# A change to a kernel

A Trainium2 kernel in raw Bass. Each change is traced through the code before it is run; then its result is given, and at the end why.

## The inputs

From the reference program:

~~~python
kernel_name = 'mk_recurrent_d1_jaxref_r4_7fe1a6'
~~~

The reference program's inputs, by name, type and shape:

~~~text
L0_attn_u: float32 [8, 1024, 256]
L0_attn_in_proj_w: float32 [1156, 256]
L0_attn_conv_w: float32 [640, 4]
L0_attn_conv_b: float32 [640]
L0_attn_dt_bias: float32 [4]
L0_attn_A_log: float32 [4]
L0_attn_D: float32 [4]
L0_attn_rms_w: float32 [512]
L0_attn_out_w: float32 [256, 512]
L0_ffn_gate_w: float32 [16, 256]
L0_ffn_w_gate: float32 [16, 256, 128]
L0_ffn_w_up: float32 [16, 256, 128]
L0_ffn_w_down: float32 [16, 128, 256]
L0_ffn_ws_gate: float32 [256, 128]
L0_ffn_ws_up: float32 [256, 128]
L0_ffn_ws_down: float32 [128, 256]
~~~

## The kernel

This version passes the check below. Parts that the changes do not touch are left out, as marked.

~~~python
from contextlib import ExitStack
import concourse.bass as bass
from concourse import mybir
F32 = mybir.dt.float32
F16 = mybir.dt.float16
I32 = mybir.dt.int32
U32 = mybir.dt.uint32
ACT = mybir.ActivationFunctionType
ALU = mybir.AluOpType
AX = mybir.AxisListType
P = 128
ds = bass.ds
def ge(eng, sem, value):
    if not isinstance(value, int) or value > 0:
        eng.wait_ge(sem, value)
def ge_apart(eng, passed, *waits):
    waits = [(sem, value if isinstance(value, int) else eng.to_reg(value)) for sem, value in waits]
    eng.wait_ge(passed, 1)
    for sem, value in waits:
# ... lines 20 to 24 left out
def reached(p, least):
    return not isinstance(p, int) or p >= least
def steps(eng, first, last, body, peel=2, period=2):
    head = -(-(first + peel) // period) * period
    for p in range(first, head):
        body(p, p % period)
    tail = last - (last - head) % period
    with eng.Fori(head // period, tail // period) as i:
        for q in range(period):
            body(period * i + q, q)
    for p in range(tail, last):
        body(p, p % period)
def bass_mixer_moe(nc, u, w_in, conv_w, conv_b, dt_bias, a_log, d_skip, rms_w, w_out,
                   gate_w, w_gate, w_up, w_down, ws_gate, ws_up, ws_down, out):
    BATCH, SEQ, DM = u.shape
    E, _, MF = w_gate.shape
    H = dt_bias.shape[0]
    DI = w_out.shape[0]
    NS = (w_in.shape[1] - 2 * DI - H) // 2
    TOK = BATCH * SEQ
    KC = DM // P
    NT = TOK // P
    GRP = 512
    NG = TOK // GRP
    TPG = GRP // P
    XB = DI // P
    NR = E + H
    NTILE = 2 * NT + E
# ... lines 53 to 56 left out
    HI, LO = 0, 1
    PARTS = ((HI, HI), (HI, LO), (LO, HI))
    WS = 64.0
# ... lines 60 to 64 left out
    tok_d = nc.dram_tensor("tok_d", [NTILE * P, 1], F32).ap()
# ... lines 66 to 69 left out
    def split_product(pe, to, weight, moving):
        for k in range(KC):
            for n, (cw, cx) in enumerate(PARTS):
                last = pe.matmul(to, weight(cw, k), moving(cx, k), start=(k == 0 and n == 0),
                                 stop=(k == KC - 1 and n == len(PARTS) - 1))
        return last
# ... lines 76 to 78 left out
    with outer:
        def keep(name, shape, dt=F32):
            return outer.enter_context(nc.sbuf_tensor(name, shape, dt))
        xnT = keep("xnT", [P, KC, 2, TOK], F16)
        win = keep("win", [P, 2, KC, CIN], F16)
        ident16 = keep("ident16", [P, P], F16)
        ident = keep("ident", [P, P])
        ones = keep("ones", [P, P])
        slot = keep("slot", [P, 2, NT], U32)
        wtop = keep("wtop", [P, 2, NT])
# ... lines 89 to 96 stand in the diff
            ps = lambda n, s: ctx.enter_context(nc.psum_tensor(n, s, F32))
            sem = lambda n: ctx.enter_context(nc.semaphore(n))
            w_raw = sb("w_raw", [P, KC, CIN + NR])
            w_rt = sb("w_rt", [P, 2, KC, NR], F16)
            xh4 = [sb(f"xh4_{q}", [P, TPG, 2, DM], F16) for q in range(2)]
# ... lines 102 to 114 left out
            w_here = sem("w_here")
# ... lines 116 to 126 left out
            hi_done = sem("hi_done")
            lo_done = sem("lo_done")
# ... lines 129 to 134 stand in the diff
            lgs_done = sem("lgs_done")
            lt_done = sem("lt_done")
# ... lines 137 to 139 left out
            def _(pool):
                pool.memset(ident[:], 0.0).then_inc(c_ident0, 1)
# ... lines 142 to 148 left out
                pool.tensor_copy(ident16[:], ident[:]).then_inc(c_ident16, 1)
# ... lines 150 to 155 left out
            def _(sp):
# ... lines 157 to 159 left out
                for k in range(KC):
                    sp.dma_start(w_raw[:, k, 0:CIN], w_in[k * P:(k + 1) * P, 0:CIN]).then_inc(w_here, 16)
                    sp.dma_start(w_raw[:, k, CIN:CIN + E], gate_w[k * P:(k + 1) * P, :]).then_inc(w_here, 16)
# ... lines 163 to 168 stand in the diff
                    if not isinstance(g, int) or g + UB < NG:
                        load(g + UB, r)
# ... lines 171 to 176 left out
                for q in range(2):
                    sp.wait_ge(xn_out[q], 16 * (NG // 2))
            @block.vector
            def _(dve):
                dve.memset(zeros[:], 0.0).then_inc(c_zero, 1)
                def low_weights():
                    dve.wait_ge(whi_done, 1)
                    dve.scalar_tensor_tensor(win[:, LO], w_raw[:, :, 0:CIN], WS, win[:, HI], ALU.mult, ALU.subtract)
                    dve.scalar_tensor_tensor(w_rt[:, LO], w_raw[:, :, CIN:], WS, w_rt[:, HI], ALU.mult,
                                             ALU.subtract).then_inc(wlo_done, 1)
# ... lines 187 to 210 left out
                def step(g, r, more=True):
# ... lines 212 to 214 left out
                    if isinstance(g, int) and g == 0:
                        low_weights()
                    if reached(g, 4):
                        logits_out(g - 4, r % 2)
# ... lines 219 to 224 stand in the diff
            def _(act):
                act.wait_ge(c_zero, 1)
                act.dma_start(tok_d.rearrange("(p r) o -> p (r o)", p=P), zeros[:]).then_inc(zeroed, 16)
# ... lines 228 to 231 left out
                def high_weights():
                    act.wait_ge(w_here, 16 * 3 * KC)
                    act.activation(win[:, HI], w_raw[:, :, 0:CIN], ACT.Copy, scale=WS)
                    act.activation(w_rt[:, HI], w_raw[:, :, CIN:], ACT.Copy, scale=WS).then_inc(whi_done, 1)
                def high(g, q):
# ... lines 237 to 239 left out
                    act.activation(xh4[q][:, :, HI, :], xn4[q][:], ACT.Copy).then_inc(hi_done, 1)
# ... lines 241 to 245 left out
                def logits_back(g, q):
                    act.wait_ge(lg_done, g + 1)
                    ge(act, lt_done, g - 1)
                    act.activation(lgs[q][:], ps_l[q][:], ACT.Copy, scale=1.0 / WS).then_inc(lgs_done, 1)
# ... lines 250 to 267 left out
            def _(pe):
# ... lines 269 to 302 left out
                turn_logits(NG - 1, 1)
        tokf = keep("tokf", [P, NT])
        with ExitStack() as ctx:
            sb = lambda n, s, d=F32: ctx.enter_context(nc.sbuf_tensor(n, s, d))
# ... lines 307 to 318 stand in the diff
            bmat = two("bmat", [NS, GRP])
            cmat = two("cmat", [NS, GRP])
            gate = two("gate", [P, H, P])
# ... lines 322 to 329 stand in the diff
            CL = two("CL", [NS, H, P])
            BL = two("BL", [P, H, NS])
            yg = sb("yg", [P, H, P])
# ... lines 333 to 340 stand in the diff
            score2, iota_e, hot0, hot1, tmp, cum = [big(i) for i in range(6)]
            hot = [hot0, hot1]
            spare = scratch[:, (NR + 6 * E) * NT:]
            best = spare[:, 0:2 * NT].rearrange("p (c j) -> p c j", c=2)
            pick, den, slot_f = [spare[:, (2 + i) * NT:(3 + i) * NT] for i in range(3)]
            before, count, tiles, tiles_in, offset, tiles_f = [
                spare[:, 5 * NT + i * E:5 * NT + (i + 1) * E] for i in range(6)]
            tiles_i = tiles_f.bitcast(I32)
            iota_t = spare[0:1, 5 * NT + 6 * E:5 * NT + 6 * E + NTILE]
            passed = scratch[0:1, 0:NTILE * E].rearrange("p (t e) -> p t e", e=E)
# ... lines 351 to 358 stand in the diff
            dtx, dta, dte, dts, dtq, dtp, dec = [t.rearrange("p (j h) -> p j h", h=H) for t in halves[0:7]]
# ... lines 360 to 362 left out
            ps_p = [ps(f"ps_p{q}", [P, GRP]) for q in range(2)]
            ps_x = ps("ps_x", [P, H, P])
            ps_bg = ps("ps_bg", [P, GRP])
            ps_y = ps("ps_y", [P, H, P])
# ... lines 367 to 375 stand in the diff
            abs_done = sem("abs_done")
# ... lines 377 to 381 left out
            decT_done = sem("decT_done")
# ... lines 383 to 388 stand in the diff
            counted = sem("counted")
            summed = sem("summed")
            counts_read = sem("counts_read")
            slots_done = sem("slots_done")
            routed = sem("routed")
# ... lines 394 to 403 stand in the diff
            conv_seq = sem("conv_seq")
            conv_done = sem("conv_done")
# ... lines 406 to 424 left out
            NB = XB + 1
# ... lines 426 to 431 stand in the diff
                return reached(n, 0)
            def chunks(p, k):
# ... lines 434 to 447 stand in the diff
                sp.wait_ge(dec_out, 32)
                def spread(table, n, rows):
                    return table[ds(n * H, H), :].rearrange("h t -> (h t)").partition_broadcast(rows)
# ... lines 451 to 457 left out
                                 ).then_inc(lin_here[q], 16)
# ... lines 459 to 474 stand in the diff
            def _(pool):
                pool.memset(cin[:, :, 0:3], 0.0).then_inc(consts, 1)
# ... lines 477 to 480 left out
                last.then_inc(eye_done, 1)
                pool.iota(iota_e, pattern=[[1, E], [0, NT]], base=-E, channel_multiplier=0,
                          allow_small_or_imprecise_dtypes=True).then_inc(c_iota, 1)
                pool.iota(iota_t, pattern=[[1, NTILE]], base=0, channel_multiplier=0,
# ... lines 485 to 491 stand in the diff
                pool.wait_ge(eye_done, 2)
                pool.wait_ge(c_iota, 3)
                def sum_squares(n):
                    pool.wait_ge(ysq_done, n + 1)
# ... lines 496 to 510 stand in the diff
                        q = k % 2
# ... lines 512 to 514 left out
                        pool.tensor_tensor(BL[q][:], L[:, :, P - 1:P].broadcast_to([P, H, NS]),
                                           btok[q][:].unsqueeze(1).broadcast_to([P, H, NS]),
                                           ALU.mult).then_inc(BL_done, 1)
                        pool.wait_ge(M_done, n + 1)
                        pool.tensor_tensor(M[q][:], M[q][:], eyeD[:], ALU.add).then_inc(MD_done, 1)
                        pool.wait_ge(silu_done, (XB + 2) * p)
                        pool.wait_ge(lin_here[q], 16 * before + 16)
                        ge(pool, y_done, n - 1)
                        pool.tensor_tensor(CL[q][:], lin[q][:],
                                           cmat_of[0](p)[:, k * P:(k + 1) * P].unsqueeze(1).broadcast_to([NS, H, P]),
# ... lines 525 to 560 stand in the diff
                    ge(act, conv_done, NB * (p - 1) + j + 1)
                    act.activation(cin[:, b, 3 + q * GRP:3 + (q + 1) * GRP], ps_p[turns_at(q, j)][:], ACT.Copy,
                                   scale=1.0 / WS)
                    ge(act, silu_done, (XB + 2) * p + j if j >= 2 else (XB + 2) * p - 1 + j)
                    act.activation(cacc[turns_at(q, j)][:], ps_p[turns_at(q, j)][:], ACT.Identity,
                                   bias=cb[:, b:b + 1], scale=cw3[:, b:b + 1]).then_inc(cin_done, 1)
                def silu(p, q, j):
# ... lines 568 to 570 left out
                    act.wait_ge(conv_done, NB * p + j + 1)
                    src = cacc[turns_at(q, j)]
                    if ORDER[j] < XB:
                        act.activation(xc[q][:, ORDER[j], :], src[:], ACT.Silu).then_inc(silu_done, 1)
                    else:
                        act.activation(bmat[q][:], src[0:NS, :], ACT.Silu).then_inc(silu_done, 1)
                        act.activation(cmat[q][:], src[NS:2 * NS, :], ACT.Silu).then_inc(silu_done, 1)
                def token_side(n, q):
# ... lines 579 to 581 left out
                    act.activation(btok[q][:], ps_bg[:, 0:NS], ACT.Copy).then_inc(btok_done, 1)
                    act.activation(xtok[q][:], ps_x[:], ACT.Copy).then_inc(xtok_done, 1)
                def gates(n, q):
                    act.wait_ge(z_done, n + 1)
                    ge(act, yg_done, n - 1)
                    act.activation(gate[q][:], ps_z[:], ACT.Tanh, scale=0.5 / WS).then_inc(gate_done, 1)
                def square(n):
                    act.wait_ge(yg_done, n + 1)
                    ge(act, o_done, n)
                    act.activation(ysq[:], ps_y[:], ACT.Square).then_inc(ysq_done, 1)
                def result(n, before, q):
# ... lines 593 to 595 left out
                    act.activation(sout[q][:], ps_o[:, 0:DM], ACT.Copy).then_inc(sout_done, 1)
                def step(p, q, proj=True, scan=True):
                    for k in range(4):
                        n, before = chunks(p, k)
# ... lines 600 to 608 left out
                        if not scan and k == 0:
                            act.wait_ge(abs_done, 1)
                            act.activation(dte, dta, ACT.Exp, scale=-1.0).then_inc(exp_done, 1)
                        if not scan and k == 1:
                            act.wait_ge(log_done, 1)
                            act.activation(dec, dta, ACT.Exp, scale=-1.0).then_inc(dec_done, 1)
                        if not scan and k == 2:
                            act.wait_ge(dec_turned, 1)
                            act.activation(decT, ps_s[:, 0:2, :], ACT.Copy).then_inc(decT_done, 1)
                        if proj:
                            for j in CBLK[k]:
# ... lines 620 to 641 stand in the diff
                    ins.then_inc(dve_seq, 1)
# ... lines 643 to 649 stand in the diff
                def step_size_out():
                    dve.wait_ge(exp_done, 1)
                    link(dve.tensor_scalar(dtp, dte, 2.0, None, ALU.add))
                    link(dve.reciprocal(dtp, dtp))
                    link(dve.tensor_tensor(dts, dte, dtp, ALU.mult))
                    link(dve.tensor_tensor(dtq, dts, dts, ALU.mult))
                    link(dve.tensor_scalar(dtp, dtq, 1.0 / 17, None, ALU.mult))
                    for c in (15, 13, 11, 9, 7, 5, 3):
                        link(dve.scalar_tensor_tensor(dtp, dtp, 1.0 / c, dtq, ALU.add, ALU.mult))
                    link(dve.scalar_tensor_tensor(dts, dtp, 1.0, dts, ALU.add, ALU.mult))
                    link(dve.tensor_scalar(dts, dts, 2.0, None, ALU.mult))
                    link(dve.scalar_tensor_tensor(dtx, dtx, 0.0, dts, ALU.max, ALU.add))
                    dve.wait_ge(rate_exp, 1)
                    dve.tensor_tensor(dta, dtx, arate[:].unsqueeze(1).broadcast_to(bc), ALU.mult
                                      ).then_inc(log_done, 1)
# ... lines 665 to 684 left out
                def count_choices():
# ... lines 686 to 690 left out
                    dve.tensor_tensor(count, cum[:, :, NT - 1], before, ALU.subtract).then_inc(counted, 1)
                    dve.wait_ge(counted, 1)
                    link(dve.tensor_tensor(cum, cum, tmp, ALU.subtract))
                def place_experts():
# ... lines 695 to 701 left out
                    dve.tensor_tensor(offset, offset, before, ALU.subtract).then_inc(counts_read, 1)
                    dve.wait_ge(counts_read, 1)
                    link(dve.tensor_tensor(cum, cum, offset.unsqueeze(2).broadcast_to([P, E, NT]), ALU.add))
                def place_tokens():
# ... lines 706 to 710 left out
                    dve.tensor_copy(slot[:, 1, :], slot_f).then_inc(slots_done, 1)
                def own_tiles():
# ... lines 713 to 717 left out
                    dve.tensor_copy(tile_expert[:], owner2).then_inc(routed, 1)
                def conv(p, q, j):
                    b = ORDER[j]
                    acc = cacc[turns_at(q, j)]
                    src = cin[:, b, q * GRP:q * GRP + GRP + 3]
                    dve.wait_ge(cin_done, NB * p + j + 1)
                    for t in range(3):
                        if t > 0:
                            dve.wait_ge(conv_seq, 2 * (NB * p + j) + t)
                        dve.scalar_tensor_tensor(acc[:], src[:, t:t + GRP], cw[:, b, t:t + 1], acc[:], ALU.mult,
                                                 ALU.add).then_inc(conv_seq if t < 2 else conv_done, 1)
                def scan_lin():
                    dve.wait_ge(decT_done, 1)
                    for c in range(2):
                        last = dve.tensor_tensor_scan(linT[:, c, :], decT[:, c, :], ones[:], 1.0, ALU.mult, ALU.mult)
                    last.then_inc(linT_done, 1)
                    dve.wait_ge(linT_done, 1)
                    dve.memset(decT[:, :, 0], 0.0).then_inc(dec_ready, 1)
# ... lines 736 to 741 stand in the diff
                                           ).then_inc(L_done, 1)
                def mix(n, q):
# ... lines 744 to 746 left out
                    dve.tensor_tensor(M[q][:], L[:], ps_bg[:, P:2 * P].unsqueeze(1).broadcast_to([P, H, P]),
                                      ALU.mult).then_inc(M_done, 1)
                def gated(n, q):
# ... lines 750 to 752 left out
                    dve.scalar_tensor_tensor(yg[:], gate[q][:], 1.0, ps_y[:], ALU.add, ALU.mult).then_inc(yg_done, 1)
                def carry(n, q, fresh):
# ... lines 755 to 759 left out
                    for h in range(H):
# ... lines 761 to 766 stand in the diff
                        if scan:
                            scans(n, before, k % 2)
# ... lines 769 to 776 stand in the diff
                            place_experts()
# ... lines 778 to 783 stand in the diff
                        if isinstance(p, int) and p == 1 and k == 0:
                            first_choice()
                        if isinstance(p, int) and p == 1 and k == 2:
                            second_choice()
                        if isinstance(p, int) and p == 2 and k == 0:
                            count_choices()
                        if isinstance(p, int) and p == 2 and k == 2:
# ... lines 791 to 804 stand in the diff
                    last = split_product(pe, ps_p[turns_at(q, j)][:],
                                         lambda c, k: win[:, c, k, DI + b * P:DI + (b + 1) * P],
                                         lambda c, k: xnT[:, k, c, ds(p * GRP, GRP)])
                    last.then_inc(projected, 1)
                def turn(p, q, n, k):
                    pe.wait_ge(silu_done, (XB + 2) * p)
# ... lines 811 to 885 left out
        NX = NTILE // TPG
        with ExitStack() as ctx:
            sb = lambda n, s, d=F32: ctx.enter_context(nc.sbuf_tensor(n, s, d))
            ps = lambda n, s: ctx.enter_context(nc.psum_tensor(n, s, F32))
# ... lines 890 to 896 stand in the diff
            tok_all = sb("tok_all", [P, 2, RT], U32)
# ... lines 898 to 912 stand in the diff
            x_here = [sem(f"x_here{q}") for q in range(2)]
            y_out = [sem(f"y_out{q}") for q in range(2)]
            x_turned = sem("x_turned")
            xT_done = sem("xT_done")
# ... lines 917 to 922 stand in the diff
            @block.sync
            def _(sp):
                sp.dma_start(tok_rows[:], tok_d.rearrange("(c r p) o -> r c (p o)", c=2, p=P)).then_inc(tr_here, 16)
                sp.dma_start(wd[:], w_down.rearrange("e m d -> m e d")).then_inc(wd_here, 16)
# ... lines 927 to 933 left out
            def _(pool):
                pool.wait_ge(tok_done, 1)
                numbers = tok_all[:].rearrange("p c r -> p (c r)")
                def step(p, q):
                    ge(pool, x_here[q], times(TPG, p, q, 0))
                    pool.tensor_copy(gi4[q][:], numbers[:, ds(TPG * p, TPG)]).then_inc(gi_done, 1)
                    ge_apart(pool, tok_done, (gi_done, p + 1), (x_turned, TPG * (p - 1)))
                    for a in range(TPG):
                        pool.indirect_dma_start(
                            out=x4[q][:, a, :], out_offset=None, in_=xn_d,
                            in_offset=bass.IndirectOffsetOnAxis(ap=gi4[q][:, a:a + 1], axis=0)
# ... lines 945 to 947 left out
            def _(pe):
# ... lines 949 to 959 left out
                def owner_of(q, a):
                    return pe.snap(owners[q][a], min_val=0, max_val=E - 1)
                def up(n, q, gq, a):
# ... lines 963 to 978 stand in the diff
                        n = TPG * p + a
                        turn(p, q, a)
                        if some(n - 1):
# ... lines 982 to 998 stand in the diff
                def xT_copy(n, q):
                    act.wait_ge(x_turned, n + 1)
                    ge(act, gu_done, n - 1)
                    act.activation(xT[q][:], ps_t[q][:], ACT.Copy).then_inc(xT_done, 1)
# ... lines 1003 to 1028 stand in the diff
                    if a == 0:
                        ge(dve, y_out[q], times(1, p, q, 0))
                    dve.tensor_copy(y4[q][:, a, :], ps_y[qa][:]).then_inc(y4_done, 1)
                def step(p, q):
                    for a in range(TPG):
# ... lines 1034 to 1036 left out
                        if some(n - 3):
                            if a == 3:
                                result(p, q, 0, 0)
# ... lines 1040 to 1054 stand in the diff
                result(NX - 1, 1, 2, 0)
                result(NX - 1, 1, 3, 1)
        with ExitStack() as ctx:
            sb = lambda n, s, d=F32: ctx.enter_context(nc.sbuf_tensor(n, s, d))
            ps = lambda n, s: ctx.enter_context(nc.psum_tensor(n, s, F32))
            sem = lambda n: ctx.enter_context(nc.semaphore(n))
            two = lambda n, s, d=F32: [sb(f"{n}{q}", s, d) for q in range(2)]
# ... lines 1062 to 1069 left out
            RING = 2
            rows = [[[sb(f"rows{q}{a}{c}", [P, DM]) for c in range(2)] for a in range(TPG)] for q in range(RING)]
# ... lines 1072 to 1076 left out
            ps_g = [ps(f"pf_g{q}", [P, GRP]) for q in range(2)]
            ps_u = [ps(f"pf_u{q}", [P, GRP]) for q in range(2)]
            ps_y = [ps(f"pf_y{q}", [P, DM]) for q in range(2)]
# ... lines 1080 to 1095 left out
            sg_done = sem("fsg_done")
# ... lines 1097 to 1099 left out
            def _(sp):
# ... lines 1101 to 1116 left out
                for q in range(2):
                    sp.wait_ge(o_out[q], 16 * (NG // 2))
            @block.gpsimd
            def _(pool):
                def step(p, q):
# ... lines 1122 to 1127 left out
                    for a in range(TPG):
                        ge_apart(pool, gi_done, (acc_done, TPG * (p - 2) + a + 1))
                        for c in range(2):
                            pool.indirect_dma_start(
                                out=rows[q][a][c][:], out_offset=None, in_=ys_d,
                                in_offset=bass.IndirectOffsetOnAxis(ap=gidx[q][a][:, c:c + 1], axis=0)
# ... lines 1134 to 1244 left out
~~~

## The check

Each version is built for the chip and then run in the instruction-level simulator with its race detector on. The run must end, and the outputs must be finite and agree with the reference within bounds. A version can fail by a data race, a semaphore race, a deadlock, NaN or inf, wrong values, a read of memory that it has not written, or a refusal by the build. The simulator fills memory that was never written with NaN and refuses most reads of bytes that still belong to an earlier tile.

## Change 1, to the kernel above

~~~diff
--- before.py
+++ after.py
@@ -89,8 +89,17 @@
         tile_expert = keep("tile_expert", [1, NTILE], I32)
         ms_all = keep("ms_all", [P, NT])
         eps = keep("eps", [P, 2])
-        wgu = keep("wgu", [P, KC, E, 2 * MF])
-        scratch = wgu[:].rearrange("p k e m -> p (k e m)")
+        wo = keep("wo", [P, H, DM])
+        cw = keep("cw", [P, XB + 1, 4])
+        cb = keep("cb", [P, XB + 1])
+        cw3 = keep("cw3", [P, XB + 1])
+        rw = keep("rw", [P, H])
+        dsk = keep("dsk", [P, H])
+        dtb = keep("dtb", [P, H])
+        alog = keep("alog", [P, H])
+        wbuf = keep("wbuf", [P, KC * E * 2 * MF])
+        wgu16 = wbuf[:].bitcast(F16).rearrange("p (c k e m) -> p c k e m", c=2, k=KC, e=E)
+        scratch = wbuf[:]
         logits = scratch[:, 0:NR * NT].rearrange("p (e j) -> p e j", e=NR)
         with ExitStack() as ctx:
             sb = lambda n, s, d=F32: ctx.enter_context(nc.sbuf_tensor(n, s, d))
@@ -129,6 +138,7 @@
             whi_done = sem("whi_done")
             wlo_done = sem("wlo_done")
             c_ident16 = sem("c_ident16")
+            p_here = sem("p_here")
             tr_done = sem("tr_done")
             xnT_done = sem("xnT_done")
             lg_done = sem("lg_done")
@@ -163,6 +173,14 @@
                     sp.dma_start(w_raw[:, k, CIN + E:], w_in[k * P:(k + 1) * P, CIN:]).then_inc(w_here, 16)
                 for g in range(1, UB):
                     load(g, g)
+                with nc.allow_non_contiguous_dma(reason="a few parameters per partition"):
+                    sp.dma_start(cw[:], conv_w.rearrange("(b p) k -> p b k", p=P)).then_inc(p_here, 16)
+                    sp.dma_start(cb[:], conv_b.rearrange("(b p) -> p b", p=P)).then_inc(p_here, 16)
+                    sp.dma_start(rw[:], rms_w.rearrange("(h p) -> p h", p=P)).then_inc(p_here, 16)
+                sp.dma_start(dtb[:], dt_bias.partition_broadcast(P)).then_inc(p_here, 16)
+                sp.dma_start(alog[:], a_log.partition_broadcast(P)).then_inc(p_here, 16)
+                sp.dma_start(dsk[:], d_skip.partition_broadcast(P)).then_inc(p_here, 16)
+                sp.dma_start(wo[:], w_out.rearrange("(h p) d -> p h d", p=P)).then_inc(p_here, 16)
                 def step(g, r):
                     q = r % 2
                     sp.wait_ge(xn_done, g + 1)
@@ -219,6 +237,10 @@
                 statistics(0, 0)
                 steps(dve, 0, NG - 1, step, peel=5, period=UB)
                 step(NG - 1, (NG - 1) % UB, more=False)
+                dve.wait_ge(p_here, 16 * 7)
+                for h in range(H):
+                    dve.tensor_scalar(wo[:, h, :], wo[:, h, :], rw[:, h:h + 1], 0.5, ALU.mult, ALU.mult)
+                dve.tensor_scalar(cw3[:], cw[:, :, 3], 1.0 / WS, None, ALU.mult)
                 for g in range(NG - 4, NG):
                     logits_out(g, g % 2)
             @block.scalar
@@ -307,12 +329,6 @@
             ps = lambda n, s: ctx.enter_context(nc.psum_tensor(n, s, F32))
             sem = lambda n: ctx.enter_context(nc.semaphore(n))
             two = lambda n, s, d=F32: [sb(f"{n}{q}", s, d) for q in range(2)]
-            wo = sb("wo", [P, H, DM])
-            cw = sb("cw", [P, XB + 1, 4])
-            cb = sb("cb", [P, XB + 1])
-            cw3 = sb("cw3", [P, XB + 1])
-            rw = sb("rw", [P, H])
-            dsk = sb("dsk", [P, H])
             cin = sb("cin", [P, XB + 1, 3 + SEQ])
             cacc = two("cacc", [P, GRP])
             xc = two("xc", [P, XB, GRP])
@@ -322,8 +338,11 @@
             dbc = two("dbc", [P, H, P])
             L = sb("L", [P, H, P])
             lin = two("lin", [NS, H, P])
+            eyeD = sb("eyeD", [P, H, P])
             eye4 = sb("eye4", [P, H, P])
-            eyeD = sb("eyeD", [P, H, P])
+            stage = sb("stage", [P, KC, 2 * MF])
+            late = [cin[:].rearrange("p b t -> p (b t)")[:, i * KC * 2 * MF:(i + 1) * KC * 2 * MF].rearrange(
+                "p (k m) -> p k m", k=KC) for i in range(2)]
             M = two("M", [P, H, P])
             xtok = two("xtok", [P, H, P])
             btok = two("btok", [P, NS])
@@ -333,8 +352,9 @@
             ysq = sb("ysq", [P, H, P])
             state = sb("state", [NS, H, P])
             sout = two("sout", [P, DM])
-            sidx = two("sidx", [P, 2], U32)
-            sval = two("sval", [P, 1])
+            SPS = 5
+            sidx = [sb(f"sidx{i}", [P, 2], U32) for i in range(SPS)]
+            sval = [sb(f"sval{i}", [P, 1]) for i in range(SPS)]
             score = logits[:, 0:E, :]
             big = lambda i: scratch[:, NR * NT + i * E * NT:NR * NT + (i + 1) * E * NT].rearrange(
                 "p (e j) -> p e j", e=E)
@@ -351,8 +371,6 @@
             owner, owner2 = [tmp[0:1].rearrange("p e j -> p (e j)")[:, i * NTILE:(i + 1) * NTILE] for i in range(2)]
             assert NTILE * E <= (NR + E) * NT
             tri = sb("tri", [P, P])
-            dtb = sb("dtb", [P, H])
-            alog = sb("alog", [P, H])
             arate = sb("arate", [P, H])
             halves = [t[:].rearrange("p h t -> p (h t)")[:, i * NT * H:(i + 1) * NT * H]
                       for t in (L, M[0], M[1], yg) for i in range(2)]
@@ -367,9 +385,6 @@
             ps_s = ps("ps_s", [P, H, P])
             ps_o = ps("ps_o", [P, GRP])
             ps_z = ps("ps_z", [P, H, P])
-            w_here = sem("w_here3")
-            exp_here = sem("exp_here")
-            p_here = sem("p_here")
             c_tri = sem("c_tri")
             c_iota = sem("c_iota")
             scored = sem("scored")
@@ -383,6 +398,10 @@
             linT_done = sem("linT_done")
             dec_ready = sem("dec_ready")
             dec_out = sem("dec_out")
+            exp_here = sem("exp_here")
+            late_here = [sem(f"late_here{i}") for i in range(2)]
+            ehi_done = sem("ehi_done")
+            elo_done = sem("elo_done")
             lin_here = [sem(f"lin_here{q}") for q in range(2)]
             ysum_seq = sem("ysum_seq")
             ysum_done = sem("ysum_done")
@@ -394,10 +413,9 @@
             dve_seq = sem("dve_seq")
             dec_here = [sem(f"dec_here{q}") for q in range(2)]
             s_out = [sem(f"s_out{q}") for q in range(2)]
-            scattered = [sem(f"scattered{q}") for q in range(2)]
+            scattered = [sem(f"scattered{i}") for i in range(SPS)]
             idx_done = sem("idx_done")
             consts = sem("consts")
-            wo_done = sem("wo_done")
             eye_done = sem("eye_done")
             projected = sem("projected")
             cin_done = sem("cin_done")
@@ -426,6 +444,8 @@
             ORDER = [XB] + list(range(XB))
             PBLK = [[0, 1], [2], [3], [4]]
             CBLK = [[0], [1, 2], [3], [4]]
+            S0 = 3
+            SBLK = [[0, 1], [2], [3], [4]]
             def turns_at(q, j):
                 return (NB * q + j) % 2
             def some(n):
@@ -434,14 +454,6 @@
                 return 4 * (p - 1) + k, 2 * (p - 1) + k // 2
             @block.sync
             def _(sp):
-                with nc.allow_non_contiguous_dma(reason="a few parameters per partition"):
-                    sp.dma_start(cw[:], conv_w.rearrange("(b p) k -> p b k", p=P)).then_inc(w_here, 16)
-                    sp.dma_start(cb[:], conv_b.rearrange("(b p) -> p b", p=P)).then_inc(w_here, 16)
-                    sp.dma_start(rw[:], rms_w.rearrange("(h p) -> p h", p=P)).then_inc(w_here, 16)
-                sp.dma_start(dtb[:], dt_bias.partition_broadcast(P)).then_inc(p_here, 16)
-                sp.dma_start(alog[:], a_log.partition_broadcast(P)).then_inc(p_here, 16)
-                sp.dma_start(dsk[:], d_skip.partition_broadcast(P)).then_inc(w_here, 16)
-                sp.dma_start(wo[:], w_out.rearrange("(h p) d -> p h d", p=P)).then_inc(w_here, 16)
                 sp.wait_ge(dec_ready, 1)
                 sp.dma_start(dec_d.rearrange("(c r) t -> r c t", r=P), decT).then_inc(dec_out, 16)
                 sp.dma_start(lin_d.rearrange("(c r) t -> r c t", r=P), linT).then_inc(dec_out, 16)
@@ -459,16 +471,26 @@
                 def store(n, q):
                     sp.wait_ge(sout_done, n + 1)
                     sp.dma_start(s_d[ds(n * P, P), :], sout[q][:]).then_inc(s_out[q], 16)
+                def expert(e, to, here):
+                    for w, table in enumerate((w_gate, w_up)):
+                        sp.dma_start(to[:, :, w * MF:(w + 1) * MF],
+                                     table[ds(e, 1)].rearrange("o (k p) m -> p (o k) m", p=P)).then_inc(here, 16)
                 def step(p, _):
                     for k in range(4):
                         n, before = chunks(p, k)
                         load(n, k % 2)
+                        if k == 2 and reached(p, 3):
+                            ge(sp, elo_done, p - 3)
+                            expert(p - 3, stage[:], exp_here)
+                        if k == 3 and isinstance(p, int) and p == NG:
+                            sp.wait_ge(conv_done, NB * NG)
+                            for i in range(2):
+                                expert(E - 2 + i, late[i], late_here[i])
                         if some(n - 3):
                             store(n - 3, 1 - k % 2)
                 steps(sp, 1, NG + 1, step)
                 for n in range(NT - 3, NT):
                     store(n, n % 2)
-                sp.wait_ge(exp_here, 16 * 2 * KC)
                 for q in range(2):
                     sp.wait_ge(s_out[q], 16 * (NT // 2))
             @block.gpsimd
@@ -485,7 +507,6 @@
                           allow_small_or_imprecise_dtypes=True).then_inc(c_iota, 1)
                 pool.iota(tokf[:], pattern=[[P, NT]], base=0, channel_multiplier=1,
                           allow_small_or_imprecise_dtypes=True).then_inc(c_iota, 1)
-                pool.wait_ge(w_here, 16 * 5)
                 for h in range(H):
                     last = pool.tensor_scalar(eyeD[:, h, :], ident[:], dsk[:, h:h + 1], None, ALU.mult)
                 last.then_inc(eye_done, 1)
@@ -496,15 +517,16 @@
                     pool.tensor_tensor(ysq[:, 0:2, :], ysq[:, 0:2, :], ysq[:, 2:4, :], ALU.add).then_inc(ysum_seq, 1)
                     pool.wait_ge(ysum_seq, n + 1)
                     pool.tensor_tensor(ysq[:, 0, :], ysq[:, 0, :], ysq[:, 1, :], ALU.add).then_inc(ysum_done, 1)
-                def scatter(m, before, q):
-                    ge(pool, scattered[q], 32 * before)
-                    pool.tensor_copy(sidx[q][:], slot[:, :, ds(m, 1)].rearrange("p c o -> p (c o)"))
-                    pool.tensor_copy(sval[q][:], tokf[:, ds(m, 1)]).then_inc(idx_done, 1)
+                def scatter(p, i):
+                    m = SPS * p + i - SPS * S0
+                    ge(pool, scattered[i], 32 * p - 32 * S0)
+                    pool.tensor_copy(sidx[i][:], slot[:, :, ds(m, 1)].rearrange("p c o -> p (c o)"))
+                    pool.tensor_copy(sval[i][:], tokf[:, ds(m, 1)]).then_inc(idx_done, 1)
                     ge_apart(pool, eye_done, (idx_done, m + 1))
                     for c in range(2):
                         pool.indirect_dma_start(
-                            out=tok_d, out_offset=bass.IndirectOffsetOnAxis(ap=sidx[q][:, c:c + 1], axis=0),
-                            in_=sval[q][:], in_offset=None).then_inc(scattered[q], 16)
+                            out=tok_d, out_offset=bass.IndirectOffsetOnAxis(ap=sidx[i][:, c:c + 1], axis=0),
+                            in_=sval[i][:], in_offset=None).then_inc(scattered[i], 16)
                 def step(p, _):
                     for k in range(4):
                         n, before = chunks(p, k)
@@ -525,36 +547,31 @@
                                            ALU.mult).then_inc(CL_done, 1)
                         if some(n - 1):
                             sum_squares(n - 1)
-                        if isinstance(p, int) and p == 3:
-                            if k == 0:
-                                pool.wait_ge(slots_done, 1)
-                            for m in range(3 * k, 3 * k + 3):
-                                scatter(m, m // 2, m % 2)
-                        elif reached(p, 4):
-                            scatter(n, before, q)
+                        if isinstance(p, int) and p == S0 and k == 0:
+                            pool.wait_ge(slots_done, 1)
+                        if reached(p, S0):
+                            for i in SBLK[k]:
+                                if not isinstance(p, int) or SPS * (p - S0) + i < NT:
+                                    scatter(p, i)
                 cmat_of = [None]
                 def with_parity(p, q):
                     cmat_of[0] = lambda _: cmat[1 - q]
                     step(p, q)
-                steps(pool, 1, NG + 1, with_parity)
+                steps(pool, 1, NG - 1, with_parity)
+                for p in range(NG - 1, NG + 1):
+                    with_parity(p, p % 2)
                 sum_squares(NT - 1)
-                for q in range(2):
-                    pool.wait_ge(scattered[q], 16 * NT)
+                for i in range(SPS):
+                    pool.wait_ge(scattered[i], 32 * len(range(i, NT, SPS)))
             @block.scalar
             def _(act):
                 act.wait_ge(consts, 1)
                 act.activation(score, score, ACT.Sigmoid).then_inc(scored, 1)
-                act.wait_ge(p_here, 32)
-                act.wait_ge(wo_done, 1)
                 act.activation(arate[:], alog[:], ACT.Exp).then_inc(rate_exp, 1)
-                def experts_in():
-                    act.wait_ge(routed, 1)
-                    for k in range(KC):
-                        rows = slice(k * P, (k + 1) * P)
-                        act.dma_start(wgu[:, k, :, 0:MF], w_gate[:, rows, :].rearrange("e p m -> p e m")
-                                      ).then_inc(exp_here, 16)
-                        act.dma_start(wgu[:, k, :, MF:2 * MF], w_up[:, rows, :].rearrange("e p m -> p e m")
-                                      ).then_inc(exp_here, 16)
+                def expert_high(e, src, here, value):
+                    act.wait_ge(here, value)
+                    act.activation(wgu16[:, HI, :, ds(e, 1), :].rearrange("p k o m -> p (k o) m"), src, ACT.Copy,
+                                   scale=WS).then_inc(ehi_done, 1)
                 def evac(p, q, j):
                     b = ORDER[j]
                     act.wait_ge(projected, NB * p + j + 1)
@@ -620,22 +637,21 @@
                                 silu(p, q, j)
                         if scan and some(n - 1):
                             square(n - 1)
-                    if isinstance(p, int) and p == 3:
-                        experts_in()
+                        if k == 3 and scan and reached(p, 3):
+                            if isinstance(p, int) and p == 3:
+                                act.wait_ge(routed, 1)
+                            expert_high(p - 3, stage[:], exp_here, 32 * p - 64)
                 step(0, 0, scan=False)
                 steps(act, 1, NG, step)
                 step(NG, 0, proj=False)
                 gates(NT - 1, 1)
                 square(NT - 1)
+                for i in range(2):
+                    expert_high(E - 2 + i, late[i], late_here[i], 32)
                 result(NT - 2, NT // 2 - 1, 0)
                 result(NT - 1, NT // 2 - 1, 1)
             @block.vector
             def _(dve):
-                dve.wait_ge(w_here, 16 * 5)
-                for h in range(H):
-                    last = dve.tensor_scalar(wo[:, h, :], wo[:, h, :], rw[:, h:h + 1], 0.5, ALU.mult, ALU.mult)
-                dve.tensor_scalar(cw3[:], cw[:, :, 3], 1.0 / WS, None, ALU.mult).then_inc(wo_done, 1)
-                dve.wait_ge(eye_done, 1)
                 seq = [0]
                 def link(ins):
                     seq[0] += 1
@@ -643,7 +659,6 @@
                     dve.wait_ge(dve_seq, seq[0])
                 bc = [P, NT, H]
                 def step_size_in():
-                    dve.wait_ge(p_here, 32)
                     link(dve.tensor_tensor(dtx, logits[:, E:NR, :].rearrange("p h j -> p j h"),
                                            dtb[:].unsqueeze(1).broadcast_to(bc), ALU.add))
                     dve.scalar_tensor_tensor(dta, dtx, -1.0, dtx, ALU.mult, ALU.max).then_inc(abs_done, 1)
@@ -736,6 +751,8 @@
                 def scans(n, before, q):
                     dve.wait_ge(dec_here[q], 16 * before + 16)
                     row = lambda t: t.rearrange("p h t -> p (h t)")
+                    if isinstance(n, int) and n == 0:
+                        dve.wait_ge(eye_done, 1)
                     ge(dve, BL_done, n)
                     ge(dve, M_done, n)
                     dve.tensor_tensor_scan(row(L[:]), row(dbc[q][:]), row(eye4[:]), 0.0, ALU.mult, ALU.add
@@ -761,6 +778,11 @@
                         last = dve.scalar_tensor_tensor(state[:, h, :], state[:, h, :], lin[q][:, h, P - 1:P],
                                                         ps_s[0:NS, h, :], ALU.mult, ALU.add)
                     last.then_inc(st_done, 1)
+                def expert_low(e, src):
+                    dve.wait_ge(ehi_done, e + 1)
+                    row = wgu16[:, :, :, ds(e, 1), :].rearrange("p c k o m -> p c (k o) m")
+                    dve.scalar_tensor_tensor(row[:, LO], src, WS, row[:, HI], ALU.mult, ALU.subtract
+                                             ).then_inc(elo_done, 1)
                 def step(p, q, proj=True, scan=True):
                     for k in range(4):
                         n, before = chunks(p, k)
@@ -769,8 +791,6 @@
                             mix(n, k % 2)
                         if not scan and k == 0:
                             step_size_in()
-                        if not scan and k == 1:
-                            step_size_out()
                         if not scan and k == 3:
                             scan_lin()
                         if isinstance(p, int) and p == 2 and k == 1:
@@ -778,6 +798,8 @@
                         if proj:
                             for j in CBLK[k]:
                                 conv(p, q, j)
+                        if not scan and k == 0:
+                            step_size_out()
                         if scan and some(n - 1):
                             gated(n - 1, 1 - k % 2)
                             carry(n - 1, 1 - k % 2, fresh=(q == 1 and k == 1))
@@ -791,14 +813,16 @@
                             place_tokens()
                         if isinstance(p, int) and p == 3 and k == 0:
                             own_tiles()
+                        if k == 3 and scan and reached(p, 3):
+                            expert_low(p - 3, stage[:])
                 step(0, 0, scan=False)
                 steps(dve, 1, NG, step)
                 step(NG, 0, proj=False)
                 gated(NT - 1, 1)
+                for i in range(2):
+                    expert_low(E - 2 + i, late[i])
             @block.tensor
             def _(pe):
-                pe.wait_ge(w_here, 16 * 5)
-                pe.wait_ge(wo_done, 1)
                 def project(p, q, j):
                     b = ORDER[j]
                     ge(pe, cin_done, NB * p + j - 1)
@@ -890,7 +914,6 @@
             sem = lambda n: ctx.enter_context(nc.semaphore(n))
             two = lambda n, s, d=F32: [sb(f"{n}{q}", s, d) for q in range(2)]
             wd = sb("wd", [P, E, DM])
-            wgu16 = sb("wgu16", [P, 2, KC, E, 2 * MF], F16)
             x4 = two("x4", [P, TPG, 2 * DM], F16)
             RT = NTILE // 2
             tok_rows = sb("tok_rows", [RT, 2, P])
@@ -898,15 +921,15 @@
             gi4 = two("gi4", [P, TPG], U32)
             y4 = two("y4", [P, TPG, DM])
             xT = two("xT", [P, 2, KC, P], F16)
-            sg = two("sg", [MF, P])
-            hid = two("hid", [MF, P])
+            sg = two("sg", [P, MF])
+            hid = two("hid", [P, MF])
+            hidT = two("hidT", [P, P])
             ps_t = [ctx.enter_context(nc.psum_tensor(f"px_t{q}", [P, 2, KC, P], F16)) for q in range(2)]
-            ps_g = [ps(f"px_g{q}", [MF, 2, P]) for q in range(2)]
+            ps_g = [ps(f"px_g{q}", [P, 2 * MF]) for q in range(2)]
+            ps_h = [ps(f"px_h{q}", [P, P]) for q in range(2)]
             ps_y = [ps(f"px_y{q}", [P, DM]) for q in range(2)]
             wd_here = sem("wd_here")
             tr_here = sem("tr_here")
-            ehi_done = sem("ehi_done")
-            elo_done = sem("elo_done")
             tr_turned = sem("tr_turned")
             tok_done = sem("tok_done")
             gi_done = sem("gi4_done")
@@ -917,6 +940,8 @@
             gu_done = sem("gu_done")
             sg_done = sem("sg_done")
             hid_done = sem("hid_done")
+            h_turned = sem("h_turned")
+            hidT_done = sem("hidT_done")
             down_done = sem("down_done")
             y4_done = sem("y4_done")
             block = ctx.enter_context(nc.Block())
@@ -963,16 +988,20 @@
                     e = owner_of(gq, a)
                     pe.wait_ge(xT_done, n + 1)
                     ge(pe, hid_done, n - 1)
-                    for w in range(2):
-                        last = split_product(pe, ps_g[q][:, w, :],
-                                             lambda c, k: wgu16[:, c, k, e, w * MF:(w + 1) * MF],
-                                             lambda c, k: xT[q][:, c, k, :])
+                    last = split_product(pe, ps_g[q][:], lambda c, k: xT[q][:, c, k, :],
+                                         lambda c, k: wgu16[:, c, k, e, :])
                     last.then_inc(gu_done, 1)
+                def turn_hidden(n, q):
+                    pe.wait_ge(hid_done, n + 1)
+                    ge(pe, hidT_done, n - 1)
+                    pe.transpose(ps_h[q][:], hid[q][:], ident[:]).then_inc(h_turned, 1)
                 def down(n, q, gq, a):
                     e = owner_of(gq, a)
-                    pe.wait_ge(hid_done, n + 1)
+                    if isinstance(n, int) and n == 0:
+                        pe.wait_ge(wd_here, 16)
+                    pe.wait_ge(hidT_done, n + 1)
                     ge(pe, y4_done, n - 1)
-                    pe.matmul(ps_y[q][:], hid[q][:], wd[:, e, :], start=True, stop=True).then_inc(down_done, 1)
+                    pe.matmul(ps_y[q][:], hidT[q][:], wd[:, e, :], start=True, stop=True).then_inc(down_done, 1)
                 def step(p, q):
                     pe.load(owners[q], tile_expert[0:1, ds(TPG * p, TPG)])
                     for a in range(TPG):
@@ -982,17 +1011,19 @@
                             up(n - 1, 1 - a % 2, 1 - q if a == 0 else q, (a - 1) % TPG)
                         if some(n - 3):
                             down(n - 3, 1 - a % 2, q if a == 3 else 1 - q, (a + 1) % TPG)
+                        if some(n - 2):
+                            turn_hidden(n - 2, a % 2)
                 pe.wait_ge(tr_here, 16)
                 for c in range(2):
-                    last = pe.transpose(ps_g[0][:, c, 0:RT], tok_rows[:, c, :], ident[0:RT, 0:RT])
+                    last = pe.transpose(ps_g[0][:, c * P:c * P + RT], tok_rows[:, c, :], ident[0:RT, 0:RT])
                 last.then_inc(tr_turned, 1)
                 pe.wait_ge(tok_done, 1)
-                pe.wait_ge(elo_done, 4)
-                pe.wait_ge(wd_here, 16)
                 steps(pe, 0, NX, step)
                 down(NTILE - 3, 1, 1, 1)
                 up(NTILE - 1, 1, 1, 3)
+                turn_hidden(NTILE - 2, 0)
                 down(NTILE - 2, 0, 1, 2)
+                turn_hidden(NTILE - 1, 1)
                 down(NTILE - 1, 1, 1, 3)
             @block.scalar
             def _(act):
@@ -1003,26 +1034,29 @@
                 def silu(n, q):
                     act.wait_ge(gu_done, n + 1)
                     ge(act, hid_done, n - 1)
-                    act.activation(sg[q][:], ps_g[q][:, 0, :], ACT.Silu, scale=1.0 / WS).then_inc(sg_done, 1)
+                    act.activation(sg[q][:], ps_g[q][:, 0:MF], ACT.Silu, scale=1.0 / WS).then_inc(sg_done, 1)
+                def hidT_copy(n, q):
+                    act.wait_ge(h_turned, n + 1)
+                    ge(act, down_done, n - 1)
+                    act.activation(hidT[q][:], ps_h[q][:], ACT.Copy).then_inc(hidT_done, 1)
                 def step(p, q):
                     for a in range(TPG):
                         n = TPG * p + a
                         xT_copy(n, a % 2)
                         if some(n - 1):
                             silu(n - 1, 1 - a % 2)
-                for n in range(4):
-                    m = slice(n * E // 4, (n + 1) * E // 4)
-                    for k in range(KC):
-                        last = act.activation(wgu16[:, HI, k, m, :], wgu[:, k, m, :], ACT.Copy, scale=WS)
-                    last.then_inc(ehi_done, 1)
+                        if some(n - 2):
+                            hidT_copy(n - 2, a % 2)
                 steps(act, 0, NX, step)
                 silu(NTILE - 1, 1)
+                hidT_copy(NTILE - 2, 0)
+                hidT_copy(NTILE - 1, 1)
             @block.vector
             def _(dve):
                 def hidden(n, q):
                     dve.wait_ge(sg_done, n + 1)
-                    ge(dve, down_done, n - 1)
-                    dve.scalar_tensor_tensor(hid[q][:], ps_g[q][:, 1, :], 1.0 / WS, sg[q][:], ALU.mult,
+                    ge(dve, h_turned, n - 1)
+                    dve.scalar_tensor_tensor(hid[q][:], ps_g[q][:, MF:2 * MF], 1.0 / WS, sg[q][:], ALU.mult,
                                              ALU.mult).then_inc(hid_done, 1)
                 def result(p, q, a, qa):
                     dve.wait_ge(down_done, TPG * p + a + 1)
@@ -1040,15 +1074,8 @@
                             else:
                                 result(p - 1, 1 - q, a + 1, (a + 1) % 2)
                 dve.wait_ge(tr_turned, 1)
-                dve.tensor_copy(tok_all[:], ps_g[0][:, :, 0:RT]
+                dve.tensor_copy(tok_all[:], ps_g[0][:].rearrange("p (c t) -> p c t", c=2)[:, :, 0:RT]
                                 ).then_inc(tok_done, 1)
-                for n in range(4):
-                    m = slice(n * E // 4, (n + 1) * E // 4)
-                    dve.wait_ge(ehi_done, n + 1)
-                    for k in range(KC):
-                        last = dve.scalar_tensor_tensor(wgu16[:, LO, k, m, :], wgu[:, k, m, :], WS,
-                                                        wgu16[:, HI, k, m, :], ALU.mult, ALU.subtract)
-                    last.then_inc(elo_done, 1)
                 steps(dve, 0, NX, step)
                 result(NX - 1, 1, 1, 1)
                 hidden(NTILE - 1, 1)
~~~

### Trace

1. Hunks in order.
 - Kept tensors: `wo`, `cw`, `cb`, `cw3`, `rw`, `dsk`, `dtb`, `alog` move outward; `wgu` becomes `wbuf`, viewed as F16 `wgu16` and as fp32 `scratch`.
 - First block: `p_here`, seven DMAs on sp, and scaling of `wo`/`cw3` on the Vector queue.
 - Second block tensors: `eyeD` swapped with `eye4`; new `stage`, `late` (views of `cin`), five `sidx`/`sval`. `w_here`, `wo_done` go; `late_here`, `ehi_done`, `elo_done` and five `scattered` come.
 - sp: `expert` loads. Pool: five scatters per step. Scalar: `expert_high`. Vector: `step_size_out` moved, `eye_done` wait moved, `expert_low`.
 - Third block: `up` swaps operands; `hid` is `[P, MF]`; new `ps_h`, `hidT`, `turn_hidden`, `hidT_copy`; the conversion loops go.

2. Sizes. `PBLK` has five blocks, so `XB = 4`, and `DI = 512`. `NS = 64` and `H = 4`; `cin` halves give `SEQ = 1024`. sp loads experts `p - 3` for p = 3..NG, plus `E - 2` and `E - 1`; full coverage needs E = NG. With E = NG = 16, NT = 64, NTILE = 144: `NTILE * E <= (NR + E) * NT` reads 2304 <= 2304, which agrees. KC = 2, DM = 256 and MF = 128 are consistent with the shapes. `scratch` has 8192 floats and needs 7424 + 560. `wgu16` needs 2·2·16·256 = 16384 halves, exactly `wbuf`.

3. Does the second block fit? Kept bytes: 65536 + 9216 + 256 + 512 + 512 + 512 + 512 + 576 + 256 + 8 + 4096 + 120 + 64 + 32768 + 256 (`tokf`) = 115200. Block: `cin` 20540, `cacc` 4096, `xc` 16384, `bmat`/`cmat` 8192, `gate` 4096, `dbc` 4096, `L` 2048, `lin` 4096, eyes 4096, `stage` 2048, `M` 4096, `xtok` 4096, `btok` 512, `CL` 4096, `BL` 2048, `yg`, `ysq`, `state`, `sout` 8192, indices 60, `tri` 512, `arate` 16: 93320. Sum 208520, against about 212992 by the Trainium skill's SBUF page. Slack is 4472. Three lines around `decT` are left out; `decT` is passed without `[:]`, as a view would be. Even 2 KiB more fits.

4. Parameters. Seven DMAs give 112, and `dve.wait_ge(p_here, 16 * 7)` matches. Are the unsignalled writes of `wo` and `cw3` seen by the next block? `score` is read there by `act.activation(score, score, ...)` after only `consts`, although `logits_out` wrote it on the Vector queue, so the block end is already the ordering point. `dtb`, `alog`, `dsk` sit behind the same point.

5. `eye_done`: scan reads `eye4`; `if isinstance(n, int) and n == 0: dve.wait_ge(eye_done, 1)` is met at p = 1, k = 0. The first increment comes before the `eyeD` loop, so it belongs to the other eye.

6. `step_size_out` at k = 0. Vector order: `step_size_in`, `conv(0)`, `step_size_out`. The last waits for `exp_done`, which Scalar issues at k = 0 after `abs_done`. Scalar's `silu(0)` needs conv 0, which precedes the wait. Scalar at k = 1 waits for `log_done`. `link` counts follow program order. No cycle.

7. `stage` handshake. p = 3: `ge(sp, elo_done, 0)` is no wait; two DMAs bring `exp_here` to 32; Scalar waits `32 * 3 - 64 = 32`, writes HI, `ehi_done` 1; Vector waits 1, writes LO, `elo_done` 1. p = 4: sp waits 1 before refilling. p = 16: sp waits 13, Scalar 448 = 14·32. Only one expert is in flight, so partial completions cannot fill a later count. sp at (4, 2) waits for Vector (3, 3), which needs only sp (3, 2) and loads already issued.

8. Does `expert_high(0)` overwrite live scratch? `act.wait_ge(routed, 1)` at p = 3 comes first; `routed` is on the last instruction of `own_tiles`, which copies into kept `tile_expert`. `slot` and `tokf` are separate. Each later e owns its own columns.

9. Is the merge `"p k o m -> p (k o) m"` acceptable with strides that do not nest? o has size 1, and the passing `slot[:, :, ds(m, 1)].rearrange("p c o -> p (c o)")` has the same form. Shapes are [P, 2, 256] on both sides.

10. `late` covers floats 0..1023 of `cin`'s 5135. sp's steps: head 4, tail 16, so p = 16 is an int. `conv_done` reaches 5·16 = 80, the awaited value, after every `cin` read; Scalar's `cin` writes precede those through `cin_done`. `expert_low(14)` waits `ehi_done` 15: fourteen from `stage`, one late. Vector issues `gated(63)` before it, so Scalar's `square(63)` is not blocked.

11. Scatters. m = 5p + i − 15. p = 3 gives 0..4 without a wait; p = 4 waits 32 on `scattered[i]`. The loop covers p = 4..13 (m up to 54), then 14 as tail (55..59), then 15 with the guard (60..63), and 16 gives none. `idx_done` rises in m order. Final waits: 13 uses for i = 0..3, 12 for i = 4, as `len(range(i, NT, SPS))`. `sidx[i]` is reused only after both its DMAs.

12. `up`: stationary `xT` [128, 128 tokens], moving `wgu16[:, c, k, e, :]` [128, 256], output [tokens, 256], one accumulation group in one bank. `PARTS` is symmetric, so exchanging roles keeps the three products. The dynamic moving operand has the form of `wd[:, e, :]`. `hidden` has one PSUM input. The transpose is fp32 to fp32 and gives [MF, tokens], the stationary for `wd`.

13. Slots of the third block: `ps_g` frees by `hid_done` n−1, `hid` by `h_turned` n−1, `ps_h` by `hidT_done` n−1, `hidT` by `down_done` n−1, each naming tile n−2. PSUM tensors number eight, one bank each if so placed. The token transposes use `ps_g[0]` columns 0..71 and 128..199, and `tok_done` precedes `up`.

14. Cycle test at tile n: PE does turn n, up n−1, down n−3, turn_hidden n−2. `down(n-3)` needs `hidT_copy(n-3)`, in Scalar's trip n−1, fed by `turn_hidden(n-3)` at the end of PE's trip n−1. `turn_hidden(n-2)` needs `hidden(n-2)`, fed by `up(n-2)`. Scalar's `hidT_copy(n-2)` needs `down(n-4)`, already issued. End: `down(141)`, `up(143)`, `turn_hidden(142)`, `down(142)`, `turn_hidden(143)`, `down(143)`; Scalar does silu 143, then copies 142 and 143; Vector does result 141, hidden 143, results 142 and 143. Each need precedes its use.

15. Removed `elo_done` and `wd_here` waits: the weights are finished before the end of the second block, an ordering point like the block end of step 4, and `down(0)` waits `wd_here` at the integer n = 0, once.

16. No fault was found. The riskiest new access is the HI write over `scratch`, closed by `act.wait_ge(routed, 1)`; next is the DMA into `cin`, closed by `sp.wait_ge(conv_done, NB * NG)`. Remaining doubt lies in the narrow space total and in omitted lines. The forecast is a pass.

Verdict before the run: it passes the check (chance of passing: 85 in 100).

### Result

The version passed the check.

## Why change 1 passed

A near version failed with a semaphore race:

~~~text
SemaphoreRace: Activation (I-3054) waits for semaphore $141 exp_here >= 480, which can be met by SP (I-1403) (incremented it to 464), SP (I-1404) (incremented it to 480) and also by SP (I-1405) (incremented it to 496), SP (I-1406) (incremented it to 512): on hardware the wait may pass after either.
~~~

From that version to this one:

~~~diff
--- before.py
+++ after.py
@@ -400,4 +400,5 @@
             dec_out = sem("dec_out")
             exp_here = sem("exp_here")
+            late_here = [sem(f"late_here{i}") for i in range(2)]
             ehi_done = sem("ehi_done")
             elo_done = sem("elo_done")
@@ -471,8 +472,8 @@
                     sp.wait_ge(sout_done, n + 1)
                     sp.dma_start(s_d[ds(n * P, P), :], sout[q][:]).then_inc(s_out[q], 16)
-                def expert(e, to):
+                def expert(e, to, here):
                     for w, table in enumerate((w_gate, w_up)):
                         sp.dma_start(to[:, :, w * MF:(w + 1) * MF],
-                                     table[ds(e, 1)].rearrange("o (k p) m -> p (o k) m", p=P)).then_inc(exp_here, 16)
+                                     table[ds(e, 1)].rearrange("o (k p) m -> p (o k) m", p=P)).then_inc(here, 16)
                 def step(p, _):
                     for k in range(4):
@@ -481,9 +482,9 @@
                         if k == 2 and reached(p, 3):
                             ge(sp, elo_done, p - 3)
-                            expert(p - 3, stage[:])
+                            expert(p - 3, stage[:], exp_here)
                         if k == 3 and isinstance(p, int) and p == NG:
                             sp.wait_ge(conv_done, NB * NG)
                             for i in range(2):
-                                expert(E - 2 + i, late[i])
+                                expert(E - 2 + i, late[i], late_here[i])
                         if some(n - 3):
                             store(n - 3, 1 - k % 2)
@@ -568,6 +569,6 @@
                 act.activation(score, score, ACT.Sigmoid).then_inc(scored, 1)
                 act.activation(arate[:], alog[:], ACT.Exp).then_inc(rate_exp, 1)
-                def expert_high(e, src):
-                    act.wait_ge(exp_here, 32 * (e + 1) if isinstance(e, int) else 32 * e + 32)
+                def expert_high(e, src, here, value):
+                    act.wait_ge(here, value)
                     act.activation(wgu16[:, HI, :, ds(e, 1), :].rearrange("p k o m -> p (k o) m"), src, ACT.Copy,
                                    scale=WS).then_inc(ehi_done, 1)
@@ -640,5 +641,5 @@
                             if isinstance(p, int) and p == 3:
                                 act.wait_ge(routed, 1)
-                            expert_high(p - 3, stage[:])
+                            expert_high(p - 3, stage[:], exp_here, 32 * p - 64)
                 step(0, 0, scan=False)
                 steps(act, 1, NG, step)
@@ -647,5 +648,5 @@
                 square(NT - 1)
                 for i in range(2):
-                    expert_high(E - 2 + i, late[i])
+                    expert_high(E - 2 + i, late[i], late_here[i], 32)
                 result(NT - 2, NT // 2 - 1, 0)
                 result(NT - 1, NT // 2 - 1, 1)
~~~

The easiest place to break is the end of the load, where three experts can be in flight. At p = NG, sp issues `expert(p - 3, stage[:], exp_here)` and then both late experts. `sp.wait_ge(conv_done, NB * NG)` protects only the old contents of `cin`; it orders no load against another.

The near version put all of these on `exp_here`. Its wait for expert 14 was 32 · 15 = 480. The message says that increments to 464 and 480 by SP (I-1403, I-1404) can meet it, and also those to 496 and 512 (I-1405, I-1406), which by the counts are expert 15's. Scalar could therefore read `late[0]` before it had landed. The message supplies the rule, and the Trainium skill's DMA page agrees: with two DMAs in flight on one semaphore, increments of the later one can fill the earlier one's count.

Here `expert(E - 2 + i, late[i], late_here[i])` gives each late buffer its own semaphore, which receives exactly two increments of 16, and `expert_high(E - 2 + i, late[i], late_here[i], 32)` waits for all of them. On `exp_here`, `ge(sp, elo_done, p - 3)` keeps one expert outstanding, and the last wait there, 448, equals the final total. Chip behaviour was not run.

The trace in hindsight. The forecast was right. The deciding test is step 7: one expert at a time on `exp_here`, with 32 at p = 3 and 448 at p = 16, both correct on recount. Step 10 followed the `late` buffers through `conv_done` and `ehi_done`, but never tested which increments can meet the `late_here` waits, the place where the near version broke. The sums 115200, 93320 and 208520 recount correctly, as do the scatter counts of 13 and 12. Steps 3 and 5 rested partly on left-out lines, and step 13 on bank placement. The pass settles for this build that space suffices and that the merged view is accepted; it settles nothing about the chip.

To carry over. When a change streams several DMA loads on one semaphore, list the loads that can be in flight at each wait, the final out-of-loop ones included. Where a later load is held back neither until the earlier wait has passed nor until the increments which that wait counts have arrived, check that it increments a different semaphore.
